# A change to a kernel

A Trainium2 kernel in raw Bass. Each change is traced through the code before it is run; then its result is given, and at the end why.

## The inputs

From the reference program:

~~~python
kernel_name = 'mk_gnn_resnorm_d2_gnn_r8_2f79fb'
~~~

The reference program's inputs, by name, type and shape:

~~~text
x: float32 [6250, 96]
src: int32 [106250]
dst: int32 [106250]
edge_attr_96: float32 [106250, 96]
L0_gnn_W_pre: float32 [96, 96]
L0_gnn_b_pre: float32 [96]
L0_gnn_W1: float32 [96, 96]
L0_gnn_b1: float32 [96]
L0_gnn_W2: float32 [96, 96]
L0_gnn_b2: float32 [96]
L1_gnn_W_lin: float32 [96, 96]
L1_gnn_b_lin: float32 [96]
L1_gnn_W_root: float32 [96, 96]
L1_gnn_b_root: float32 [96]
~~~

## The kernel

This version passes the check below.

~~~python
from contextlib import ExitStack
import concourse.bass as bass
from concourse import mybir
F32 = mybir.dt.float32
I32 = mybir.dt.int32
ALU = mybir.AluOpType
ACT = mybir.ActivationFunctionType
AX = mybir.AxisListType
P = 128
N_NODES, D = 6250, 96
N_EDGES = 106250
EPS = 1e-5
ROWS = 128
UT = 5
GU = 3
BODY_TILES = N_EDGES // ROWS
REM = N_EDGES - BODY_TILES * ROWS
UNITS = BODY_TILES // UT
TAILS = [ROWS] * (BODY_TILES - UNITS * UT) + [REM]
ALL_UNITS = UNITS + 1
COLS = BODY_TILES + 1
GROUPS = UNITS // GU + 1
GT = GU * UT
LAST_COL = (GROUPS - 1) * GT
WIN = 128
WINDOWS = -(-N_NODES // WIN)
GS, ES, MS = 8, 4, 6
EARLY = 6
EARLY_TILES = EARLY * UT
CT = 4
CN = CT * P
NT = -(-N_NODES // P)
NP = NT * P
CHUNKS = -(-NT // CT)
REST = N_NODES - (NT - 1) * P
BATCHES = -(-EARLY_TILES // CT)
XT_AT = (0, 1, 4, 8, CHUNKS)
SLACK = 700
PHASES = (10, 8)
LATER = 2
assert REM > 0 and NT == (CHUNKS - 1) * CT + 1 and UT * D <= 512 and EARLY <= GS
def needed(c):
    edges = -(-N_EDGES * CN * (c + 1) // N_NODES) + SLACK
    return min(-(-edges // (ROWS * GT)), GROUPS)
def group_of(u):
    return min(u // GU, GROUPS - 1)
def first_unit(g):
    return g * GU
def last_unit(g):
    return UNITS if g == GROUPS - 1 else g * GU + GU - 1
def sizes(u):
    return [ROWS] * UT if u < UNITS else TAILS
def schedule(phases):
    after = [[] for _ in range(ALL_UNITS)]
    rest = []
    added = [min(last_unit(g) + LATER, ALL_UNITS) for g in range(GROUPS)]
    for g in range(GROUPS):
        if added[g] < ALL_UNITS:
            after[added[g]].append(("add", g))
        else:
            rest.append(("add", g))
    for c in range(CHUNKS):
        start = added[needed(c) - 1]
        for p in range(phases):
            if start + p < ALL_UNITS and needed(c) < GROUPS - 1:
                after[start + p].append((p, c))
            elif c < CHUNKS - 2:
                rest.append((p, c))
    ends = [("add", GROUPS - 2)] * (("add", GROUPS - 2) in rest)
    ends += [x for x in rest if x[0] != "add"]
    head = ends + [(p, CHUNKS - 2) for p in range(0)]
    two = []
    for p in range(phases):
        two.append((p, CHUNKS - 2))
    one = [(p, CHUNKS - 1) for p in range(phases)]
    last = [("add", GROUPS - 1)] if ("add", GROUPS - 1) in rest else []
    body = two[:2] + last
    for p in range(phases):
        body += two[p + 2:p + 3] + one[p:p + 1]
    return after, head + body
def build(nc, x, xT_in, src, dst, first, edge, edge_tail, W_pre, b_pre, W1, b1, W2, b2,
          WlinT, b_lin, WrootT, b_root, out):
    with ExitStack() as ctx:
        def sb(name, shape, dt=F32):
            return ctx.enter_context(nc.sbuf_tensor(name, shape, dt))
        def sem(name):
            return ctx.enter_context(nc.semaphore(name))
        def sems(name):
            return [sem(name + "_r0"), sem(name + "_r1")]
        table = [nc.dram_tensor("table_h", (NP, D), F32).ap(),
                 nc.dram_tensor("table_t", (NP, D), F32).ap()]
        xT = sb("xT", [D + 1, NP])
        sumT = sb("sumT", [D + 1, NP + WIN])
        x2 = sb("x2", [P, NT, D])
        root = sb("root", [P, NT, D])
        dinv = sb("dinv", [P, NT])
        srcs = sb("srcs", [P, COLS], I32)
        dsts = sb("dsts", [P, COLS], I32)
        base = sb("base", [P, GROUPS], I32)
        rel = sb("rel", [P, COLS])
        taken = sb("taken", [P, GROUPS])
        ident = sb("ident", [P, P])
        iota = sb("iota", [P, WIN])
        win_start = sb("win_start", [P, WINDOWS])
        w_pre = sb("w_pre", [D + 1, D])
        w1 = sb("w1", [D, D])
        b1c = sb("b1c", [D, 1])
        w2 = sb("w2", [D + 1, D])
        w_lin = sb("w_lin", [D + 1, D])
        w_root = sb("w_root", [D + 1, D])
        gath = sb("gath", [P, GS * UT, D])
        edg = sb("edg", [P, ES, UT, D])
        msg = sb("msg", [P, MS, UT, D + 1])
        onehot = sb("onehot", [P, MS, UT, WIN])
        colsT = sb("colsT", [D + 1, 2, CN])
        xc = sb("xc", [P, 2, CT, D])
        y1 = sb("y1", [D + 1, 2, CN])
        y2 = sb("y2", [P, 2, CT, D])
        z = sb("z", [P, 2, CT, D])
        x2c = sb("x2c", [P, 2, CT, D])
        x2T = sb("x2T", [D + 1, 2, CN])
        ship = sb("ship", [P, 2, CT, D])
        bns = sb("bns", [P, 2, CT, 6])
        mean = sb("mean", [P, 2, CT])
        gap = sb("gap", [P, 2, CT])
        gap_sq = sb("gap_sq", [P, 2, CT])
        spread = sb("spread", [P, 2, 2, CT])
        inv = sb("inv", [P, 2, 2, CT])
        slot_idx = sb("slot_idx", [P, UT], I32)
        dst_f = sb("dst_f", [P, UT])
        extent = sb("extent", [P, 6])
        worst = sb("worst", [1, 1])
        flag = sb("flag", [1, 1], I32)
        def bank(name, shape):
            return ctx.enter_context(nc.psum_tensor(name, shape, F32))
        segs = bank("segs", [P, 2, 512])
        bank_a, bank_b, bank_c = (bank(f"bank_{q}", [P, 512]) for q in "abc")
        bank_d = bank("bank_d", [P, 512])
        edg_ps = bank("edg_ps", [P, 2, 512])
        seg = segs[:, :, 0:WIN]
        area_a = (bank_a, segs[:, 0, WIN:2 * WIN])
        area_b = (bank_b, segs[:, 1, WIN:WIN + P])
        area_c = (bank_c, bank_d[:, 0:P])
        iota_ps = bank_d[:, 512 - WIN:512]
        s_pad = sem("s_pad")
        s_ones = sem("s_ones")
        s_init = sem("s_init")
        s_identz = sem("s_identz")
        s_const = sem("s_const")
        s_zero = sem("s_zero")
        s_xT = [sem(f"s_xT{q}") for q in range(4)]
        s_wpre = sem("s_wpre")
        s_src_early = sem("s_src_early")
        s_src = sem("s_src")
        s_dst = sem("s_dst")
        s_w = sem("s_w")
        s_rel = sem("s_rel")
        s_ext = sem("s_ext")
        s_extT = sem("s_extT")
        s_flag = sem("s_flag")
        s_hmm = sem("s_hmm")
        s_h = sem("s_h")
        s_tab = sems("s_tab")
        s_xrows = [sem(f"s_xrows{b}") for b in range(BATCHES)]
        s_xrows_turned = sem("s_xrows_turned")
        s_xrows_kept = sem("s_xrows_kept")
        s_gath = [[sem(f"s_gath{r}_{s}") for s in range(GS)] for r in range(2)]
        s_edge = [sem(f"s_edge{s}") for s in range(ES)]
        s_edge_ps = sem("s_edge_ps")
        s_msg = sem("s_msg")
        s_oh = sems("s_oh")
        s_seg = sems("s_seg")
        s_add = sems("s_add")
        s_cleared = sems("s_cleared")
        s_go = sem("s_go")
        s_lidx = sems("s_lidx")
        s_lgath = sems("s_lgath")
        s_ledge = sem("s_ledge")
        s_lmsg = sem("s_lmsg")
        s_ldst = sems("s_ldst")
        s_lrel = sems("s_lrel")
        s_loh = sems("s_loh")
        s_lseg = sems("s_lseg")
        s_ladd = sems("s_ladd")
        s_xc = [sem(f"s_xc{s}") for s in range(2)]
        s_x1 = sem("s_x1")
        s_y1mm = sem("s_y1mm")
        s_x1n = sem("s_x1n")
        s_y1 = sem("s_y1")
        s_y2mm = sem("s_y2mm")
        s_y2 = sem("s_y2")
        s_zx = sem("s_zx")
        s_z = sem("s_z")
        s_x2 = sem("s_x2")
        s_x2t = sem("s_x2t")
        s_x2T = sem("s_x2T")
        s_tmm = sem("s_tmm")
        s_rmm = sem("s_rmm")
        s_root = sem("s_root")
        s_t = sem("s_t")
        s_agg = sem("s_agg")
        s_aggn = sem("s_aggn")
        s_f1 = sem("s_f1")
        s_f2 = sem("s_f2")
        s_f3 = sem("s_f3")
        s_y = sem("s_y")
        s_out = [sem(f"s_out{s}") for s in range(2)]
        s_stat = sems("s_stat")
        s_mean = sems("s_mean")
        s_var = sems("s_var")
        s_sqrt = sems("s_sqrt")
        s_inv = sems("s_inv")
        s_shipped = [sem(f"s_shipped{s}") for s in range(2)]
        plans = [schedule(n) for n in PHASES]
        def go_round(r, unit, add, step):
            after, rest = plans[r]
            def follow(items):
                for what, i in items:
                    if what == "add":
                        add(i)
                    else:
                        step(what, i, i, i % 2, 1 if i == CHUNKS - 1 else CT)
            for u in range(ALL_UNITS):
                unit(u)
                follow(after[u])
            follow(rest)
        def again(r, step):
            for c in range(CHUNKS):
                n = CHUNKS + c
                for p in range(PHASES[r]):
                    step(p, n, c, n % 2, 1 if c == CHUNKS - 1 else CT)
        def nodes_of(c, tiles=CT):
            return slice(c * CN, c * CN + tiles * P)
        def tiles_of(c, tiles=CT):
            return slice(c * CT, c * CT + tiles)
        def flat(a):
            return a.rearrange("p t d -> p (t d)")
        def rows_of(tab, c, tiles):
            return tab[c * CN:c * CN + tiles * P, :].rearrange("(t p) d -> p t d", p=P)
        def by_tile(bank, tiles, d=D):
            return bank[:, 0:tiles * d].rearrange("p (t d) -> p t d", d=d)
        def per_node(v, tiles):
            return v.unsqueeze(2).to_broadcast([P, tiles, D])
        def gathers_before(r, u):
            from_unit = EARLY if r == 0 else 0
            return sum(16 * len(sizes(v)) for v in range(from_unit, u + 1) if v % GS == u % GS)
        def edges_landed(u):
            return sum(16 * (1 if v < UNITS else len(TAILS)) for v in range(u + 1) if v % ES == u % ES)
        def batch(b):
            return range(b * CT, min((b + 1) * CT, EARLY_TILES))
        def slot_tiles(u):
            s = u % GS
            return slice(s * UT, s * UT + len(sizes(u)))
        def left_flag(eng):
            eng.wait_ge(s_flag, 1)
            reg = eng.alloc_register("left_flag")
            eng.reg_load(reg, flag[0:1, 0:1])
            return reg
        block = ctx.enter_context(nc.Block())
        @block.sync
        def _(sp):
            sp.dma_start(w_pre[0:D, :], W_pre).then_inc(s_wpre, 16)
            for q in range(4):
                cols = slice(XT_AT[q] * CN, min(XT_AT[q + 1] * CN, N_NODES))
                sp.dma_start(xT[0:D, cols], xT_in[:, cols]).then_inc(s_xT[q], 16)
            sp.wait_ge(s_pad, 1)
            sp.dma_start(dsts[0:ROWS, 0:COLS - 1], dst[0]).then_inc(s_dst, 16)
            sp.dma_start(base[:], first.partition_broadcast(P)).then_inc(s_dst, 16)
            sp.dma_start(dsts[0:REM, COLS - 1:COLS], dst[1]).then_inc(s_dst, 16)
            sp.dma_start(srcs[0:ROWS, EARLY_TILES:COLS - 1], src[0][:, EARLY_TILES:]).then_inc(s_src, 16)
            sp.dma_start(srcs[0:REM, COLS - 1:COLS], src[1]).then_inc(s_src, 16)
            def store_h(c, tiles):
                sp.wait_ge(s_h, c + 1)
                sp.dma_start(rows_of(table[0], c, tiles), root[:, tiles_of(c, tiles), :]
                             ).then_inc(s_tab[0], 16)
            def load_edges(u):
                s = u % ES
                if u < UNITS:
                    sp.dma_start(edg[0:ROWS, s].rearrange("p j d -> p (j d)"),
                                 edge[u * ROWS:(u + 1) * ROWS, :]).then_inc(s_edge[s], 16)
                else:
                    for j, k in enumerate(TAILS):
                        sp.dma_start(edg[0:k, s, j, :], edge_tail[j * ROWS:j * ROWS + k, :]
                                     ).then_inc(s_edge[s], 16)
            for c in range(CHUNKS):
                store_h(c, CT if c < CHUNKS - 1 else 1)
            for u in range(ES):
                load_edges(u)
            for dst_tile, src_ap in ((w1[:], W1), (b1c[:], b1),
                                     (w2[0:D, :], W2), (w2[D:D + 1, :], b2),
                                     (w_lin[0:D, :], WlinT), (w_lin[D:D + 1, :], b_lin),
                                     (w_root[0:D, :], WrootT), (w_root[D:D + 1, :], b_root)):
                sp.dma_start(dst_tile, src_ap).then_inc(s_w, 16)
            def unit_0(u):
                if u + ES < ALL_UNITS:
                    sp.wait_ge(s_edge_ps, u + 1)
                    load_edges(u + ES)
            def step_0(p, n, c, s, tiles):
                if p == 0:
                    if n >= 2:
                        sp.wait_ge(s_zx, n - 1)
                    if tiles == CT:
                        sp.dma_start(xc[:, s], rows_of(x, c, CT)).then_inc(s_xc[s], 16)
                    else:
                        sp.dma_start(xc[0:REST, s, 0, :], x[N_NODES - REST:N_NODES, :]
                                     ).then_inc(s_xc[s], 16)
                if p == 9:
                    sp.wait_ge(s_t, n + 1)
                    sp.dma_start(rows_of(table[1], c, tiles), ship[:, s, 0:tiles, :]
                                 ).then_inc(s_shipped[s], 16)
            def step_1(p, n, c, s, tiles):
                if p == 7:
                    sp.wait_ge(s_y, n + 1)
                    if tiles == CT:
                        sp.dma_start(rows_of(out, c, CT), ship[:, s]).then_inc(s_out[s], 16)
                    else:
                        sp.dma_start(out[N_NODES - REST:N_NODES, :], ship[0:REST, s, 0, :]
                                     ).then_inc(s_out[s], 16)
            def nothing(i):
                pass
            flag_reg = left_flag(sp)
            go_round(0, unit_0, nothing, step_0)
            go_round(1, nothing, nothing, step_1)
            with sp.If_ne(flag_reg, 0):
                with sp.Fori(0, UNITS) as g:
                    sp.wait_ge(s_lmsg, g + 1)
                    sp.dma_start(edg[0:ROWS, 0].rearrange("p j d -> p (j d)"),
                                 edge[bass.ds(g * ROWS, ROWS), :]).then_inc(s_ledge, 16)
                sp.wait_ge(s_lmsg, UNITS + 1)
                for j, k in enumerate(TAILS):
                    sp.dma_start(edg[0:k, 0, j, :], edge_tail[j * ROWS:j * ROWS + k, :]
                                 ).then_inc(s_ledge, 16)
                again(0, step_0)
                again(1, step_1)
                for s in range(2):
                    sp.wait_ge(s_out[s], 16 * CHUNKS)
            sp.wait_ge(s_out[0], 16 * (CHUNKS // 2 + 1))
            sp.wait_ge(s_out[1], 16 * (CHUNKS // 2))
        @block.gpsimd
        def _(pool):
            pool.iota(iota[:], [[1, WIN]], base=0, channel_multiplier=0,
                      allow_small_or_imprecise_dtypes=True)
            pool.memset(ident[:], 0.0).then_inc(s_identz, 1)
            pool.wait_ge(s_identz, 1)
            pool.affine_select(out=ident[:], in_=ident[:], compare_op=ALU.not_equal, fill=1.0, base=0,
                               pattern=[[-1, P]], channel_multiplier=1).then_inc(s_const, 1)
            pool.wait_ge(s_src_early, 16)
            for t in range(EARLY_TILES):
                pool.indirect_dma_start(
                    gath[0:ROWS, t, :], None, x,
                    bass.IndirectOffsetOnAxis(ap=srcs[0:ROWS, t:t + 1], axis=0)
                ).then_inc(s_xrows[t // CT], 16)
            pool.iota(win_start[:], [[WIN, WINDOWS]], base=0, channel_multiplier=0,
                      allow_small_or_imprecise_dtypes=True).then_inc(s_const, 1)
            pool.wait_ge(s_src, 16 * 2)
            pool.wait_ge(s_tab[0], 16 * CHUNKS)
            def gather(r, u):
                if r == 0:
                    if u >= GS:
                        pool.wait_ge(s_msg, u - GS + 1)
                elif u >= GS:
                    pool.wait_ge(s_seg[1], group_of(u - GS) + 1)
                for j, k in enumerate(sizes(u)):
                    t = u * UT + j
                    pool.indirect_dma_start(
                        gath[0:k, u % GS * UT + j, :], None, table[r],
                        bass.IndirectOffsetOnAxis(ap=srcs[0:k, t:t + 1], axis=0)
                    ).then_inc(s_gath[r][u % GS], 16)
            for u in range(EARLY, ALL_UNITS):
                gather(0, u)
            pool.wait_ge(s_msg, ALL_UNITS)
            for s in range(2):
                pool.wait_ge(s_shipped[s], 16 * len(range(s, CHUNKS, 2)))
            for u in range(ALL_UNITS):
                gather(1, u)
            flag_reg = left_flag(pool)
            with pool.If_ne(flag_reg, 0):
                for r in range(2):
                    if r == 1:
                        for s in range(2):
                            pool.wait_ge(s_shipped[s], 16 * CHUNKS)
                    with pool.Fori(0, UNITS) as g:
                        pool.wait_ge(s_lidx[r], g + 1)
                        pool.sem_inc(s_go, 1)
                        for j in range(UT):
                            pool.indirect_dma_start(
                                gath[0:ROWS, j, :], None, table[r],
                                bass.IndirectOffsetOnAxis(ap=slot_idx[0:ROWS, j:j + 1], axis=0)
                            ).then_inc(s_lgath[r], 16)
                    pool.wait_ge(s_lidx[r], UNITS + 1)
                    for j, k in enumerate(TAILS):
                        pool.indirect_dma_start(
                            gath[0:k, j, :], None, table[r],
                            bass.IndirectOffsetOnAxis(ap=slot_idx[0:k, j:j + 1], axis=0)
                        ).then_inc(s_lgath[r], 16)
        @block.scalar
        def _(act):
            act.dma_start(srcs[0:ROWS, 0:EARLY_TILES], src[0][:, 0:EARLY_TILES]).then_inc(s_src_early, 16)
            act.dma_start(w_pre[D:D + 1, :], b_pre).then_inc(s_wpre, 16)
            for c in range(CHUNKS):
                tiles = CT if c < CHUNKS - 1 else 1
                act.wait_ge(s_hmm, c + 1)
                act.activation(flat(root[:, tiles_of(c, tiles), :]), (bank_b, bank_c)[c % 2][:, 0:tiles * D],
                               ACT.Gelu).then_inc(s_h, 1)
            act.wait_ge(s_init, 1)
            for b in range(BATCHES + 1):
                if b < BATCHES:
                    act.wait_ge(s_xrows_turned, b + 1)
                    cols = slice(0, len(batch(b)) * P)
                    act.copy(x2T[0:D, b % 2, cols], bank_a[0:D, cols]).then_inc(s_xrows_kept, 1)
                if b > 0:
                    c = CHUNKS + b - 1
                    act.wait_ge(s_hmm, c + 1)
                    tiles = batch(b - 1)
                    act.activation(flat(gath[:, tiles.start:tiles.stop, :]),
                                   (bank_b, bank_c)[c % 2][:, 0:len(tiles) * D], ACT.Gelu
                                   ).then_inc(s_h, 1)
            def unit_0(u):
                s = u % ES
                act.wait_ge(s_edge[s], edges_landed(u))
                if u >= 2:
                    act.wait_ge(s_msg, u - 1)
                if u < UNITS:
                    act.copy(edg_ps[0:ROWS, u % 2, 0:UT * D], edg[0:ROWS, s].rearrange("p j d -> p (j d)")
                             ).then_inc(s_edge_ps, 1)
                else:
                    for j, k in enumerate(TAILS):
                        last = act.copy(edg_ps[0:k, u % 2, j * D:(j + 1) * D], edg[0:k, s, j, :])
                    last.then_inc(s_edge_ps, 1)
            def step_0(p, n, c, s, tiles):
                if p == 2:
                    act.wait_ge(s_y1mm, n + 1)
                    act.activation(y1[0:D, s, 0:tiles * P], area_a[tiles == 1][0:D, 0:tiles * P], ACT.Gelu,
                                   bias=b1c[:, 0:1]).then_inc(s_y1, 1)
                if p == 4:
                    act.wait_ge(s_y2mm, n + 1)
                    act.activation(flat(y2[:, s, 0:tiles]), area_b[tiles == 1][:, 0:tiles * D], ACT.Gelu
                                   ).then_inc(s_y2, 1)
                    act.wait_ge(s_var[0], n + 1)
                    act.activation(spread[:, s, :, 0:tiles], spread[:, s, :, 0:tiles], ACT.Sqrt
                                   ).then_inc(s_sqrt[0], 1)
                if p == 7:
                    act.wait_ge(s_x2t, n + 1)
                    act.copy(x2T[0:D, s, 0:tiles * P], area_a[tiles == 1][0:D, 0:tiles * P]).then_inc(s_x2T, 1)
                if p == 9:
                    act.copy(flat(x2[:, tiles_of(c, tiles), :]), flat(x2c[:, s, 0:tiles]))
                    act.wait_ge(s_rmm, n + 1)
                    act.copy(flat(root[:, tiles_of(c, tiles), :]), area_c[tiles == 1][:, 0:tiles * D]
                             ).then_inc(s_root, 1)
            def step_1(p, n, c, s, tiles):
                if p == 4:
                    act.wait_ge(s_var[1], n + 1)
                    act.activation(spread[:, s, 0, 0:tiles], spread[:, s, 0, 0:tiles], ACT.Sqrt
                                   ).then_inc(s_sqrt[1], 1)
            def nothing(i):
                pass
            flag_reg = left_flag(act)
            act.wait_ge(s_w, 8 * 16)
            act.wait_ge(s_tab[0], 16 * CHUNKS)
            go_round(0, unit_0, nothing, step_0)
            go_round(1, nothing, nothing, step_1)
            with act.If_ne(flag_reg, 0):
                for r in range(2):
                    with act.Fori(0, UNITS) as g:
                        act.wait_ge(s_ladd[r], g * WINDOWS + 1)
                        act.copy(slot_idx[0:ROWS, :], srcs[0:ROWS, bass.ds(g * UT, UT)]
                                 ).then_inc(s_lidx[r], 1)
                    act.wait_ge(s_ladd[r], UNITS * WINDOWS + 1)
                    act.copy(slot_idx[0:ROWS, 0:len(TAILS)], srcs[0:ROWS, UNITS * UT:COLS]
                             ).then_inc(s_lidx[r], 1)
                    again(r, (step_0, step_1)[r])
        def general_dve(dve, r, rows):
            dve.memset(sumT[:], 0.0).then_inc(s_cleared[r], 1)
            dve.wait_ge(s_cleared[r], 1)
            if r == 0:
                dve.wait_ge(s_const, 2)
                dve.sem_inc(s_lmsg, 1)
            dve.sem_inc(s_ladd[r], 1)
            def general_unit(g, ks):
                k, tiles = ROWS, len(ks)
                dve.wait_ge(s_ladd[r], g * WINDOWS + 1)
                dve.tensor_copy(dst_f[0:k, 0:tiles], dsts[0:k, bass.ds(g * UT, tiles)]).then_inc(s_ldst[r], 1)
                if r == 0:
                    dve.wait_ge(s_lgath[0], g * (16 * UT) + 16 * tiles)
                    dve.wait_ge(s_ledge, g * 16 + 16 * (tiles if ks is TAILS else 1))
                    if ks is TAILS:
                        for j, rows_j in enumerate(ks):
                            last = dve.tensor_tensor(msg[0:rows_j, 0, j, 0:D], gath[0:rows_j, j, :],
                                                     edg[0:rows_j, 0, j, :], ALU.mult)
                        last.then_inc(s_lmsg, 1)
                    else:
                        dve.tensor_tensor(msg[0:k, 0, 0:tiles, 0:D], gath[0:k, 0:tiles],
                                          edg[0:k, 0, 0:tiles], ALU.mult).then_inc(s_lmsg, 1)
                with dve.Fori(0, WINDOWS) as w:
                    dve.wait_ge(s_ldst[r], g + 1)
                    dve.wait_ge(s_ladd[r], g * WINDOWS + w + 1)
                    dve.tensor_scalar(rel[0:k, 0:tiles], dst_f[0:k, 0:tiles],
                                      win_start[0:k, bass.ds(w, 1)], None, ALU.subtract
                                      ).then_inc(s_lrel[r], 1)
                    dve.wait_ge(s_lrel[r], g * WINDOWS + w + 1)
                    dve.tensor_tensor(
                        onehot[0:k, 0, 0:tiles],
                        iota_ps[0:k].unsqueeze(1).to_broadcast([k, tiles, WIN]),
                        rel[0:k, 0:tiles].unsqueeze(2).to_broadcast([k, tiles, WIN]),
                        ALU.is_equal).then_inc(s_loh[r], 1)
                    dve.wait_ge(s_lseg[r], g * WINDOWS + w + 1)
                    dve.tensor_tensor(sumT[0:rows, bass.ds(w * WIN, WIN)],
                                      sumT[0:rows, bass.ds(w * WIN, WIN)],
                                      seg[0:rows, 0, :], ALU.add).then_inc(s_ladd[r], 1)
            with dve.Fori(0, UNITS) as g:
                general_unit(g, sizes(0))
            general_unit(UNITS, TAILS)
            dve.wait_ge(s_ladd[r], ALL_UNITS * WINDOWS + 1)
        def mean_and_var(dve, r, n, s, tiles, ready):
            dve.wait_ge(ready, n + 1)
            for t in range(tiles):
                last = dve.bn_stats(bns[:, s, t, :], z[:, s, t, :])
            last.then_inc(s_stat[r], 1)
            dve.wait_ge(s_stat[r], n + 1)
            even, dev_even, odd, dev_odd = (bns[:, s, 0:tiles, q] for q in (1, 2, 4, 5))
            m, g, q, v = mean[:, s, 0:tiles], gap[:, s, 0:tiles], gap_sq[:, s, 0:tiles], \
                spread[:, s, 0, 0:tiles]
            dve.tensor_tensor(m, even, odd, ALU.add)
            dve.tensor_tensor(g, even, odd, ALU.subtract)
            dve.tensor_tensor(v, dev_even, dev_odd, ALU.add).then_inc(s_mean[r], 1)
            dve.wait_ge(s_mean[r], n * 2 + 1)
            dve.tensor_scalar(m, m, 0.5, None, ALU.mult)
            dve.scalar_tensor_tensor(out=q, in0=g, scalar=0.25, in1=g, op0=ALU.mult, op1=ALU.mult)
            dve.tensor_scalar(v, v, 1.0 / D, EPS, ALU.mult, ALU.add).then_inc(s_mean[r], 1)
            dve.wait_ge(s_mean[r], n * 2 + 2)
            dve.tensor_tensor(v, v, q, ALU.add).then_inc(s_var[r], 1)
        def normalise(dve, s, tiles, to):
            for t in range(tiles):
                last = dve.tensor_scalar(to[:, s, t, :], z[:, s, t, :], mean[:, s, t:t + 1],
                                         inv[:, s, 0, t:t + 1], ALU.subtract, ALU.mult)
            return last
        def node_stage_0(dve, p, n, c, s, tiles):
            if p == 0:
                if n < CHUNKS:
                    dve.wait_ge(s_add[0], needed(c))
                if n >= 2:
                    dve.wait_ge(s_x1n, n - 1)
                dve.tensor_tensor(colsT[:, s, 0:tiles * P], sumT[:, nodes_of(c, tiles)],
                                  xT[:, nodes_of(c, tiles)], ALU.add).then_inc(s_x1, 1)
                dve.wait_ge(s_x1, n + 1)
                dve.memset(sumT[:, nodes_of(c, tiles)], 0.0).then_inc(s_zero, 1)
            if p == 3:
                dve.wait_ge(s_x1n, n + 1)
                dve.wait_ge(s_xc[s], n // 2 * 16 + 16)
                turned = by_tile(area_c[tiles == 1], tiles, D + 1)
                dve.tensor_scalar(spread[:, s, 1, 0:tiles], turned[:, :, D], -1.0, 1.0,
                                  ALU.add, ALU.max)
                dve.tensor_tensor(z[:, s, 0:tiles], xc[:, s, 0:tiles], turned[:, :, 0:D], ALU.add
                                  ).then_inc(s_zx, 1)
            if p == 4:
                dve.wait_ge(s_zx, n + 1)
                dve.wait_ge(s_y2, n + 1)
                dve.tensor_tensor(z[:, s, 0:tiles], z[:, s, 0:tiles], y2[:, s, 0:tiles], ALU.add
                                  ).then_inc(s_z, 1)
                mean_and_var(dve, 0, n, s, tiles, s_z)
            if p == 5:
                dve.wait_ge(s_sqrt[0], n + 1)
                dve.reciprocal(inv[:, s, :, 0:tiles], spread[:, s, :, 0:tiles]).then_inc(s_inv[0], 1)
                dve.wait_ge(s_inv[0], n + 1)
                if n >= 2:
                    dve.wait_ge(s_root, n - 1)
                normalise(dve, s, tiles, x2c).then_inc(s_x2, 1)
                dve.tensor_copy(dinv[:, tiles_of(c, tiles)], inv[:, s, 1, 0:tiles])
            if p == 9:
                dve.wait_ge(s_tmm, n + 1)
                if n >= 2:
                    dve.wait_ge(s_shipped[s], n // 2 * 16)
                dve.tensor_tensor(ship[:, s, 0:tiles], by_tile(area_b[tiles == 1], tiles),
                                  per_node(inv[:, s, 1, 0:tiles], tiles), ALU.mult).then_inc(s_t, 1)
        def node_stage_1(dve, p, n, c, s, tiles):
            if p == 0:
                if n < CHUNKS:
                    dve.wait_ge(s_add[1], needed(c))
                if n >= 2:
                    dve.wait_ge(s_aggn, n - 1)
                dve.tensor_copy(colsT[0:D, s, 0:tiles * P], sumT[0:D, nodes_of(c, tiles)]
                                ).then_inc(s_agg, 1)
            if p == 2:
                dve.wait_ge(s_aggn, n + 1)
                dve.tensor_tensor(z[:, s, 0:tiles], by_tile(area_b[tiles == 1], tiles),
                                  per_node(dinv[:, tiles_of(c, tiles)], tiles), ALU.mult
                                  ).then_inc(s_f1, 1)
                dve.wait_ge(s_f1, n + 1)
                dve.tensor_tensor(z[:, s, 0:tiles], z[:, s, 0:tiles], root[:, tiles_of(c, tiles), :],
                                  ALU.add).then_inc(s_f2, 1)
                dve.wait_ge(s_f2, n + 1)
                dve.scalar_tensor_tensor(out=flat(z[:, s, 0:tiles]), in0=flat(z[:, s, 0:tiles]),
                                         scalar=0.0, in1=flat(x2[:, tiles_of(c, tiles), :]),
                                         op0=ALU.max, op1=ALU.add).then_inc(s_f3, 1)
                mean_and_var(dve, 1, n, s, tiles, s_f3)
            if p == 5:
                dve.wait_ge(s_sqrt[1], n + 1)
                dve.reciprocal(inv[:, s, 0, 0:tiles], spread[:, s, 0, 0:tiles]).then_inc(s_inv[1], 1)
                if n == 0:
                    for q in range(2):
                        dve.wait_ge(s_shipped[q], 16 * len(range(q, CHUNKS, 2)))
                if n >= 2:
                    dve.wait_ge(s_out[s], n // 2 * 16)
                dve.wait_ge(s_inv[1], n + 1)
                normalise(dve, s, tiles, ship).then_inc(s_y, 1)
        @block.vector
        def _(dve):
            dve.memset(srcs[:, COLS - 1:COLS], 0)
            dve.memset(dsts[:, COLS - 1:COLS], N_NODES - 1)
            dve.memset(xT[:, N_NODES:NP], 0.0).then_inc(s_pad, 1)
            dve.wait_ge(s_pad, 1)
            for q in range(4):
                dve.memset(xT[D:D + 1, XT_AT[q] * CN:min(XT_AT[q + 1] * CN, NP)], 1.0).then_inc(s_ones, 1)
            dve.wait_ge(s_const, 1)
            dve.tensor_copy(iota_ps, iota[:])
            dve.memset(msg[:, :, :, D:D + 1], 1.0)
            dve.memset(y1[D:D + 1, :, :], 1.0)
            dve.memset(x2T[D:D + 1, :, :], 1.0).then_inc(s_init, 1)
            taken_at = [0] + [needed(c) for c in range(CHUNKS)]
            for c in range(CHUNKS):
                if taken_at[c + 1] > taken_at[c]:
                    dve.memset(taken[:, taken_at[c]:taken_at[c + 1]], float(CN * c))
            dve.memset(sumT[:], 0.0).then_inc(s_zero, 1)
            dve.wait_ge(s_dst, 3 * 16)
            dve.memset(rel[:], 0.0).then_inc(s_rel, 1)
            dve.wait_ge(s_rel, 1)
            dve.tensor_tensor(
                rel[0:ROWS, 0:LAST_COL].rearrange("p (g j) -> p g j", j=GT),
                dsts[0:ROWS, 0:LAST_COL].rearrange("p (g j) -> p g j", j=GT),
                base[0:ROWS, 0:GROUPS - 1].unsqueeze(2).to_broadcast([ROWS, GROUPS - 1, GT]),
                ALU.subtract)
            dve.tensor_tensor(
                rel[0:ROWS, LAST_COL:COLS - 1], dsts[0:ROWS, LAST_COL:COLS - 1],
                base[0:ROWS, GROUPS - 1:GROUPS].to_broadcast([ROWS, COLS - 1 - LAST_COL]), ALU.subtract)
            dve.tensor_tensor(rel[0:REM, COLS - 1:COLS], dsts[0:REM, COLS - 1:COLS],
                              base[0:REM, GROUPS - 1:GROUPS], ALU.subtract)
            dve.tensor_tensor(taken[:], taken[:], base[:], ALU.subtract).then_inc(s_rel, 1)
            dve.wait_ge(s_rel, 2)
            dve.tensor_reduce(extent[:, 0:1], rel[:], AX.X, ALU.max)
            dve.tensor_reduce(extent[:, 1:2], rel[:], AX.X, ALU.min)
            dve.tensor_reduce(extent[:, 5:6], taken[:], AX.X, ALU.max).then_inc(s_ext, 1)
            dve.wait_ge(s_ext, 1)
            dve.tensor_scalar(extent[:, 3:4], extent[:, 0:1], -float(WIN - 1), None, ALU.add)
            dve.tensor_scalar(extent[:, 4:5], extent[:, 1:2], -1.0, None, ALU.mult).then_inc(s_ext, 1)
            dve.wait_ge(s_extT, 1)
            dve.tensor_reduce(worst[:], bank_a[0:1, 0:3 * P], AX.X, ALU.max).then_inc(s_ext, 1)
            dve.wait_ge(s_ext, 3)
            dve.tensor_scalar(flag[:], worst[:], 0.0, None, ALU.is_gt).then_inc(s_flag, 1)
            flag_reg = left_flag(dve)
            dve.wait_ge(s_zero, 1)
            dve.wait_ge(s_init, 1)
            for r in range(2):
                rows = (D + 1, D)[r]
                def unit(u, r=r):
                    s = u % MS
                    if u >= MS:
                        dve.wait_ge(s_seg[r], group_of(u - MS) + 1)
                    if u < UNITS:
                        dve.tensor_tensor(
                            onehot[0:ROWS, s], iota_ps[0:ROWS].unsqueeze(1).to_broadcast([ROWS, UT, WIN]),
                            rel[0:ROWS, u * UT:(u + 1) * UT].unsqueeze(2).to_broadcast([ROWS, UT, WIN]),
                            ALU.is_equal).then_inc(s_oh[r], 1)
                    else:
                        for j, k in enumerate(TAILS):
                            t = u * UT + j
                            last = dve.tensor_tensor(onehot[0:k, s, j, :], iota_ps[0:k, :],
                                                     rel[0:k, t:t + 1].to_broadcast([k, WIN]), ALU.is_equal)
                        last.then_inc(s_oh[r], 1)
                    if r == 1:
                        return
                    dve.wait_ge(s_edge_ps, u + 1)
                    if u < EARLY:
                        dve.wait_ge(s_h, CHUNKS - (-(u + 1) * UT // CT))
                    else:
                        dve.wait_ge(s_gath[0][u % GS], gathers_before(0, u))
                    if u < UNITS:
                        dve.tensor_tensor(
                            msg[0:ROWS, s, :, 0:D], gath[0:ROWS, slot_tiles(u), :],
                            edg_ps[0:ROWS, u % 2, 0:UT * D].rearrange("p (j d) -> p j d", d=D),
                            ALU.mult).then_inc(s_msg, 1)
                    else:
                        for j, k in enumerate(TAILS):
                            last = dve.tensor_tensor(msg[0:k, s, j, 0:D], gath[0:k, u % GS * UT + j, :],
                                                     edg_ps[0:k, u % 2, j * D:(j + 1) * D], ALU.mult)
                        last.then_inc(s_msg, 1)
                def add(g, r=r, rows=rows):
                    b = dve.value_load(base[0:1, g:g + 1], min_val=0, max_val=N_NODES - 1)
                    dve.wait_ge(s_seg[r], g + 1)
                    if g > 0:
                        dve.wait_ge(s_add[r], g)
                    dve.tensor_tensor(sumT[0:rows, bass.ds(b, WIN)], sumT[0:rows, bass.ds(b, WIN)],
                                      seg[0:rows, g % 2, :], ALU.add).then_inc(s_add[r], 1)
                def step(p, n, c, s, tiles, r=r):
                    (node_stage_0, node_stage_1)[r](dve, p, n, c, s, tiles)
                if r == 1:
                    dve.wait_ge(s_root, CHUNKS)
                    dve.wait_ge(s_zero, CHUNKS + 1)
                go_round(r, unit, add, step)
            with dve.If_ne(flag_reg, 0):
                for r in range(2):
                    def step_again(p, n, c, s, tiles, r=r):
                        (node_stage_0, node_stage_1)[r](dve, p, n, c, s, tiles)
                    general_dve(dve, r, (D + 1, D)[r])
                    again(r, step_again)
                    if r == 0:
                        dve.wait_ge(s_root, 2 * CHUNKS)
                        dve.wait_ge(s_zero, 2 * CHUNKS + 1)
        @block.tensor
        def _(pe):
            pe.wait_ge(s_wpre, 32)
            def product(bank, left_T, w, tiles):
                for t in range(tiles):
                    last = pe.matmul(bank[:, t * D:(t + 1) * D], left_T[:, t * P:(t + 1) * P], w[:],
                                     start=True, stop=True)
                return last
            for c in range(CHUNKS):
                tiles = CT if c < CHUNKS - 1 else 1
                if c in XT_AT:
                    pe.wait_ge(s_xT[XT_AT.index(c)], 16)
                    pe.wait_ge(s_ones, XT_AT.index(c) + 1)
                if c >= 2:
                    pe.wait_ge(s_h, c - 1)
                product((bank_b, bank_c)[c % 2], xT[:, c * CN:c * CN + tiles * P], w_pre, tiles
                        ).then_inc(s_hmm, 1)
            pe.wait_ge(s_const, 1)
            for b in range(BATCHES + 1):
                if b < BATCHES:
                    pe.wait_ge(s_xrows[b], 16 * len(batch(b)))
                    if b > 0:
                        pe.wait_ge(s_xrows_kept, b)
                    for t, tile in enumerate(batch(b)):
                        last = pe.transpose(bank_a[0:D, t * P:t * P + ROWS], gath[0:ROWS, tile, :],
                                            ident[0:ROWS, 0:ROWS])
                    last.then_inc(s_xrows_turned, 1)
                if b > 0:
                    c = CHUNKS + b - 1
                    pe.wait_ge(s_h, c - 1)
                    pe.wait_ge(s_xrows_kept, b)
                    product((bank_b, bank_c)[c % 2], x2T[:, (b - 1) % 2], w_pre, len(batch(b - 1))
                            ).then_inc(s_hmm, 1)
            pe.wait_ge(s_ext, 2)
            for q in range(3):
                last = pe.transpose(bank_a[0:1, q * P:(q + 1) * P], extent[:, 3 + q:4 + q], ident[:])
            last.then_inc(s_extT, 1)
            flag_reg = left_flag(pe)
            pe.wait_ge(s_w, 8 * 16)
            pe.wait_ge(s_init, 1)
            def freed(sem, n, tiles):
                before = n if tiles == CT else n - 1
                if before > 0:
                    pe.wait_ge(sem, before)
            def step_0(p, n, c, s, tiles):
                if p == 1:
                    pe.wait_ge(s_x1, n + 1)
                    freed(s_x2T, n, tiles)
                    pe.matmul(area_a[tiles == 1][0:D, 0:tiles * P], w1[:], colsT[0:D, s, 0:tiles * P],
                              start=True, stop=True).then_inc(s_y1mm, 1)
                    freed(s_root, n, tiles)
                    for t in range(tiles):
                        last = pe.transpose(area_c[tiles == 1][:, t * (D + 1):(t + 1) * (D + 1)],
                                            colsT[:, s, t * P:(t + 1) * P], ident[0:D + 1, 0:D + 1])
                    last.then_inc(s_x1n, 1)
                if p == 3:
                    pe.wait_ge(s_y1, n + 1)
                    freed(s_t, n, tiles)
                    product(area_b[tiles == 1], y1[:, s], w2, tiles).then_inc(s_y2mm, 1)
                if p == 6:
                    pe.wait_ge(s_x2, n + 1)
                    for t in range(tiles):
                        last = pe.transpose(area_a[tiles == 1][0:D, t * P:(t + 1) * P], x2c[:, s, t, :], ident[:])
                    last.then_inc(s_x2t, 1)
                if p == 8:
                    pe.wait_ge(s_x2T, n + 1)
                    product(area_b[tiles == 1], x2T[:, s], w_lin, tiles).then_inc(s_tmm, 1)
                    product(area_c[tiles == 1], x2T[:, s], w_root, tiles).then_inc(s_rmm, 1)
            def step_1(p, n, c, s, tiles):
                if p == 1:
                    pe.wait_ge(s_agg, n + 1)
                    freed(s_f1, n, tiles)
                    for t in range(tiles):
                        last = pe.transpose(area_b[tiles == 1][:, t * D:(t + 1) * D],
                                            colsT[0:D, s, t * P:(t + 1) * P], ident[0:D, 0:D])
                    last.then_inc(s_aggn, 1)
            def nothing(i):
                pass
            for r in range(2):
                rows = (D + 1, D)[r]
                def unit(u, r=r, rows=rows):
                    g = group_of(u)
                    pe.wait_ge(s_oh[r], u + 1)
                    if r == 0:
                        pe.wait_ge(s_msg, u + 1)
                    else:
                        pe.wait_ge(s_gath[1][u % GS], gathers_before(1, u))
                    if u == first_unit(g) and g >= 2:
                        pe.wait_ge(s_add[r], g - 1)
                    n = len(sizes(u))
                    for j, k in enumerate(sizes(u)):
                        values = msg[0:k, u % MS, j, 0:rows] if r == 0 else gath[0:k, u % GS * UT + j, 0:rows]
                        last = pe.matmul(seg[0:rows, g % 2, :], values, onehot[0:k, u % MS, j, :],
                                         start=(u == first_unit(g) and j == 0),
                                         stop=(u == last_unit(g) and j == n - 1))
                    if u == last_unit(g):
                        last.then_inc(s_seg[r], 1)
                go_round(r, unit, nothing, (step_0, step_1)[r])
            with pe.If_ne(flag_reg, 0):
                for r in range(2):
                    rows = (D + 1, D)[r]
                    def general_unit(g, ks, r=r, rows=rows):
                        tiles = len(ks)
                        with pe.Fori(0, WINDOWS) as w:
                            if r == 0:
                                pe.wait_ge(s_lmsg, g + 2)
                            else:
                                pe.wait_ge(s_lgath[1], g * (16 * UT) + 16 * tiles)
                            pe.wait_ge(s_loh[r], g * WINDOWS + w + 1)
                            pe.wait_ge(s_ladd[r], g * WINDOWS + w + 1)
                            for j, k in enumerate(ks):
                                values = msg[0:k, 0, j, 0:rows] if r == 0 else gath[0:k, j, 0:rows]
                                last = pe.matmul(seg[0:rows, 0, :], values, onehot[0:k, 0, j, :],
                                                 start=(j == 0), stop=(j == tiles - 1))
                            last.then_inc(s_lseg[r], 1)
                    with pe.Fori(0, UNITS) as g:
                        general_unit(g, sizes(0))
                    general_unit(UNITS, TAILS)
                    again(r, (step_0, step_1)[r])
def kernel(**inputs):
    import numpy as np
    import concourse.bacc as bacc
    from concourse.bass_utils import run_bass_kernel_spmd
    a = {k: np.asarray(v) for k, v in inputs.items()}
    def edge_columns(e):
        body = e[:BODY_TILES * ROWS].reshape(BODY_TILES, ROWS).T
        return body, e[BODY_TILES * ROWS:].reshape(REM, 1)
    src_body, src_tail = edge_columns(a["src"])
    dst_body, dst_tail = edge_columns(a["dst"])
    edge_body = a["edge_attr_96"][:UNITS * UT * ROWS].reshape(UNITS, UT, ROWS, D).transpose(0, 2, 1, 3)
    arrays = {
        "x": a["x"], "xT": a["x"].T,
        "src_body": src_body, "src_tail": src_tail, "dst_body": dst_body, "dst_tail": dst_tail,
        "first": a["dst"][::GT * ROWS][:GROUPS],
        "edge": edge_body.reshape(UNITS * ROWS, UT * D), "edge_tail": a["edge_attr_96"][UNITS * UT * ROWS:],
        "W_pre": a["L0_gnn_W_pre"], "b_pre": a["L0_gnn_b_pre"].reshape(1, D),
        "W1": a["L0_gnn_W1"], "b1": a["L0_gnn_b1"].reshape(D, 1),
        "W2": a["L0_gnn_W2"], "b2": a["L0_gnn_b2"].reshape(1, D),
        "WlinT": a["L1_gnn_W_lin"].T, "b_lin": a["L1_gnn_b_lin"].reshape(1, D),
        "WrootT": a["L1_gnn_W_root"].T, "b_root": a["L1_gnn_b_root"].reshape(1, D),
    }
    arrays = {k: np.ascontiguousarray(v) for k, v in arrays.items()}
    nc = bacc.Bacc("TRN2", target_bir_lowering=False, num_devices=1)
    d = {k: nc.dram_tensor(f"in_{k}", v.shape, mybir.dt.from_np(v.dtype), kind="ExternalInput").ap()
         for k, v in arrays.items()}
    out = nc.dram_tensor("out_y", (N_NODES, D), F32, kind="ExternalOutput").ap()
    build(nc, d["x"], d["xT"], (d["src_body"], d["src_tail"]), (d["dst_body"], d["dst_tail"]),
          d["first"], d["edge"], d["edge_tail"], d["W_pre"], d["b_pre"], d["W1"], d["b1"], d["W2"], d["b2"],
          d["WlinT"], d["b_lin"], d["WrootT"], d["b_root"], out)
    r = run_bass_kernel_spmd(nc, [{f"in_{k}": v for k, v in arrays.items()}], core_ids=[0])
    return r.results[0]["out_y"]
~~~

## The check

Each version is built for the chip and then run in the instruction-level simulator with its race detector on. The run must end, and the outputs must be finite and agree with the reference within bounds. A version can fail by a data race, a semaphore race, a deadlock, NaN or inf, wrong values, a read of memory that it has not written, or a refusal by the build. The simulator fills memory that was never written with NaN and refuses most reads of bytes that still belong to an earlier tile.

## Change 1, to the kernel above

~~~diff
--- before.py
+++ after.py
@@ -10,7 +10,7 @@
 N_NODES, D = 6250, 96
 N_EDGES = 106250
 EPS = 1e-5
-ROWS = 128
+ROWS = 127
 UT = 5
 GU = 3
 BODY_TILES = N_EDGES // ROWS
~~~

### Trace

1. The diff has one hunk: `ROWS = 128` becomes `ROWS = 127`. It touches everything derived from it: `BODY_TILES`, `REM`, `UNITS`, `TAILS`, `COLS`, `needed`, the schedule, the host reshapes, and the partition extents of `srcs`, `dsts`, `rel`, `gath`, `edg`, `msg` and `onehot`. It also touches the early transposes into `bank_a`.

2. Constants. 106250 // 127 = 836 (106172 edges), so `REM` = 78. `UNITS` = 167, `TAILS` = [127, 78], `ALL_UNITS` = 168 and `COLS` = 837. `GROUPS` = 167 // 3 + 1 = 56, and `LAST_COL` = 825. The old values were 830, 10, 166, [10], 167, 831, 56 and 825. The asserts hold: NT = 49 = 12*4+1, and 5*96 = 480. SBUF grows by 24 bytes in each of three tensors, about 72 bytes in all, so space does not matter.

3. Host arrays. `dst_body` is [127, 836], matching `dsts[0:ROWS, 0:COLS - 1]`. `first` uses stride 15*127 = 1905 and gives ceil(106250/1905) = 56 entries, matching `base`. `edge_body` takes 167*5*127 = 106045 edges. `edge_tail` holds 205 = 127+78 rows, and slices `j * ROWS` to `+ k` end at 205. This closes.

4. Is partition 127 of `rel` defined for the extent reductions? `dve.memset(rel[:], 0.0)` covers it, and the zero is harmless to max and min. The subtract writes only rows 0:127, and the tail column writes rows 0:78. `onehot`, `msg` and the segment matmuls slice `[0:k]`. For tails, `edges_landed(167)` counts 16*2 for two DMAs and `gathers_before` counts 16 per tile, matching the issues. This closes.

5. Early batches. For t = 0..29, Pool gathers `gath[0:ROWS, t, :]`, that is, partitions 0 to 126. `pe.transpose(bank_a[0:D, t * P:t * P + ROWS], gath[0:ROWS, tile, :], ...)` writes columns 0..126, 128..254, 256..382 and 384..510 in batch 0. Columns 127, 255, 383 and 511 are skipped.

6. Who reads those columns? ACT does, through `act.copy(x2T[0:D, b % 2, cols], bank_a[0:D, cols])` with `cols = slice(0, len(batch(b)) * P)` = 0:512 for b = 0. Does anything write them earlier? The h products before this use `bank_b` and `bank_c`. The `extent` transposes into `bank_a` come after this loop in PE order. `iota_ps` is in `bank_d`, and `area_a` is not used until the rounds. No write exists, so the copy reads PSUM never written. It waits only on `s_xrows_turned`, so this happens on every schedule.

7. Where does that data go? If the read were let through, the NaN fill would enter columns 127, 255, 383 and 511 of `x2T`, become output partition 127 of `product(...)`, and the Gelu would write it to `gath[:, tiles.start:tiles.stop, :]` on partition 127. Later messages read `gath[0:ROWS, ...]`, so it would not reach the output. The read itself remains a fault.

8. Schedule. `needed(c)` is ceil((8704*(c+1)+700)/1905), capped at 56. c = 0 gives 9404/1905, so 5. c = 10 gives 96444/1905, so 51; its start is `added[50]` = 152+2 = 154, and ten phases end at 163, inside 168. This closes for chunks 0 to 10.

9. c = 11 gives 104448+700 = 105148. 55*1905 = 104775 is smaller, so `needed(11)` = 56. With 128 rows, 55*1920 = 105600 was enough and the value was 55. `added[54]` = 166 < 168, so add 54 runs inside the loop, while add 55 goes to `rest`. Then `body = two[:2] + last` places step (0, 11) before ("add", 55).

10. On DVE, step (0, 11) executes `dve.wait_ge(s_add[0], needed(c))`, waiting for 56. Adds 0..54 have given 55. The 56th increment comes from `add(55)`, later in the same DVE stream. Nothing else increments `s_add[0]`, so VectorE would block for ever at the end of round 0. This is a second certain fault, regardless of timing.

11. Remaining places: last group 55 covers units 165, 166 and 167, with `start` on unit 165's first tile and `stop` on unit 167's second tile. The `MS` and `GS` ring waits use `group_of`, which follows the new counts. These close.

12. Ranking. Two faults are certain: the never-written `bank_a` columns read by ACT in the first early batch, and the DVE self-wait at step (0, 11). The read comes long before the wait, in the prologue. The forecast is that the run stops first on the read of unwritten PSUM; if that read were tolerated, it would end in the deadlock.

Verdict before the run: it reads memory that it has not written, or goes out of bounds (chance of passing: 2 in 100).

### Result

The version read memory that it had not written, or went out of bounds.

~~~text
RuntimeError: Attempt to read data for psum tensor bank_a (id: 2) accessed memory that's partially uninitialized
~~~

## Trying a fix

Steps 5 and 6 found this: `bank_a` in the message is the 0:512 source of the early `act.copy`, missing four columns. The repair tried here supplies defined rows for full transposes, which also defines `x2T` for `product`. Steps 9 and 10's self-wait is mended by ordering `last` first.

~~~diff
--- before.py
+++ after.py
@@ -75,5 +75,5 @@
     one = [(p, CHUNKS - 1) for p in range(phases)]
     last = [("add", GROUPS - 1)] if ("add", GROUPS - 1) in rest else []
-    body = two[:2] + last
+    body = last + two[:2]
     for p in range(phases):
         body += two[p + 2:p + 3] + one[p:p + 1]
@@ -341,4 +341,5 @@
             pool.iota(iota[:], [[1, WIN]], base=0, channel_multiplier=0,
                       allow_small_or_imprecise_dtypes=True)
+            pool.memset(gath[:, 0:EARLY_TILES, :], 0.0)
             pool.memset(ident[:], 0.0).then_inc(s_identz, 1)
             pool.wait_ge(s_identz, 1)
@@ -730,6 +731,5 @@
                         pe.wait_ge(s_xrows_kept, b)
                     for t, tile in enumerate(batch(b)):
-                        last = pe.transpose(bank_a[0:D, t * P:t * P + ROWS], gath[0:ROWS, tile, :],
-                                            ident[0:ROWS, 0:ROWS])
+                        last = pe.transpose(bank_a[0:D, t * P:(t + 1) * P], gath[:, tile, :], ident[:])
                     last.then_inc(s_xrows_turned, 1)
                 if b > 0:
~~~

Zeroed `gath` rows feed full transposes, so every copied column is written. The memset precedes the one that raises `s_identz`, which Pool awaits before its gathers; PE then waits for `s_xrows`. With `last` first, add 55 supplies the 56th increment before step (0, 11) waits. No semaphore count changes. The main risk is an ordering report on the new memset or a value bound in the 127-row layout; both look small. Chance of passing: 88 in 100.

The patched version passed the check.

The pass confirms that the hunks together suffice; none was tested alone, no run showed the self-wait, and the patched version was not run on a chip. The patch cures both faults and keeps `ROWS = 127`. It costs one added Pool memset. Placing `last` first adds no needless order, since step (0, 11) already needs all 56 adds. The copy and `product` could instead be narrowed to `ROWS` columns per tile.

## Why change 1 failed

The message and the stated check give the rule for a copy such as this `act.copy`: no read of bytes never written. `ROWS` equal to `P` protected the copy before; `needed(11)` = 55 protected the wait, which must not precede its own increment on one engine.

On a chip the stale columns reach only partition 127 of `gath`, so by the code this read alone is harmless. The failing version would still hang there on its second fault (not run).

The trace in hindsight. Steps 5, 6, 9 and 10 hold by the code. Step 7's containment to partition 127 was not run. The first run stopped before the deadlock of steps 9 and 10, and the patched version mends both faults at once, so neither result confirms nor refutes it. The first result does bear out the ranking in step 12, that the prologue read is met first. Step 6 says that the copy waits only on `s_xrows_turned`; ScalarE also waits for `s_init` before that loop, but nothing behind `s_init` writes `bank_a`. Step 11 says that the `GS` ring waits use `group_of`; that is so in round 1, while in round 0 the gathers wait for `s_msg` at `u - GS + 1`, which counts units and holds as well.

To carry over. When a tile's row count is lowered below the partition count, compare each transpose's output width, which follows the rows, with the width its consumer reads, which may still follow `P`; also recompute rounded group counts against any wait that precedes its own increment on the same engine.
